# A change to a kernel

A Trainium2 kernel in raw Bass. Each change is traced through the code before it is run; then its result is given, and at the end why.

## The inputs

From the reference program:

~~~python
kernel_name = 'mk_conv_seq_d2_conv_nchw512_80eca2'
~~~

The reference program's inputs, by name, type and shape:

~~~text
x: float32 [8, 512, 32, 32]
L0_conv_Wq: float32 [512, 512]
L0_conv_bq: float32 [512]
L0_conv_Wk: float32 [512, 512]
L0_conv_bk: float32 [512]
L0_conv_Wv: float32 [512, 512]
L0_conv_bv: float32 [512]
L0_conv_Wo: float32 [512, 512]
L0_conv_bo: float32 [512]
L0_conv_gamma: float32 [512]
L0_conv_beta: float32 [512]
L1_conv_gamma: float32 [512]
L1_conv_beta: float32 [512]
L1_conv_w_qkv: float32 [1536, 512]
L1_conv_b_qkv: float32 [1536]
L1_conv_w_proj: float32 [512, 512]
L1_conv_b_proj: float32 [512]
~~~

## The kernel

This version passes the check below. Parts that the changes do not touch are left out, as marked.

~~~python
from contextlib import ExitStack
import numpy as np
import concourse.bass as bass
from concourse import mybir
F32 = mybir.dt.float32
F32R = mybir.dt.float32r
BF16 = mybir.dt.bfloat16
ALU = mybir.AluOpType
ACT = mybir.ActivationFunctionType
AX_X = mybir.AxisListType.X
B, C, N = 8, 512, 1024
P = 128
HEADS = 8
D = C // HEADS
CT = C // P
NT = N // P
HALF = 512
NH = N // HALF
GROUPS = 32
GC = C // GROUPS
EPS = 1e-5
XT_SLOTS = 4
SLOTS = 3
GRAN = 16
HI, LO = 0, 1
THREE = ((HI, HI), (HI, LO), (LO, HI))
class Arena:
    def __init__(self, tensor, size):
        self.tensor, self.size, self.at = tensor, size, 0
    def take(self, *shape):
        n = int(np.prod(shape))
        assert self.at + n <= self.size, (self.at, n, self.size)
        view = self.tensor[:, self.at:self.at + n]
        self.at += n
        if len(shape) > 1:
            names = "abcdef"[:len(shape)]
            view = view.rearrange(f"p ({' '.join(names)}) -> p {' '.join(names)}",
                                  **dict(zip(names[1:], shape[1:])))
        return view
def f(ap):
    return ap.bitcast(F32)
def build(nc, x, wq_t, wv_t, wk, wo_t, bq0, bv0, bk0, bo0, gamma0, beta0, gamma1, beta1, w1, bqkv1, bproj1, out):
    y_dram = nc.dram_tensor("y_dram", [B, C, N], F32).ap()
    xn_dram = nc.dram_tensor("xn_dram", [B, P, 2, CT, N], F32R).ap()
    w1_dram = nc.dram_tensor("w1_dram", [GRAN, P, 2, CT, P], F32R).ap()
# ... lines 46 to 48 left out
    def rows(w):
        return w.rearrange("(j p) m -> p j m", p=P)
    def column(v):
        return v.rearrange("(j p) -> p j", p=P)
    with ExitStack() as ctx:
        def sb(name, shape, dt):
            return ctx.enter_context(nc.sbuf_tensor(name, shape, dt))
        def sem(name):
            return ctx.enter_context(nc.semaphore(name))
        R_SIZE, A_SIZE = 265 * 128, 64 * 256
# ... lines 59 to 83 left out
        q_hl, k_hl = r1.take(2, 2, N), r1.take(2, 2, N)
        mx = r1.take(N)
        ones_r = r1.take(P)
        hid = r1.take(2, CT, N)
# ... lines 88 to 97 left out
        SMALL = 676
# ... lines 99 to 101 left out
        ones64 = s.take(D)
        max2 = s.take(2, NT, NH)
        max_cols = s.take(2, D)
        mean_var = s.take(CT, B, 2)
# ... lines 106 to 124 left out
        psum = [ctx.enter_context(nc.psum_tensor(f"psum{i}", [P, 2, HALF], F32)) for i in range(4)]
        def bank(i):
            return psum[i // 2][:, i % 2, :]
        w_loaded = [sem("w_loaded0"), sem("w_loaded1")]
        consts_loaded = sem("consts_loaded")
# ... lines 130 to 173 left out
        q_free = [sem("q_free0"), sem("q_free1")]
        k_copied = sem("k_copied")
        k_step = sem("k_step")
        v_first_full, v_first_done = sem("v_first_full"), sem("v_first_done")
        sums_full, sums_copied = sem("sums_full"), sem("sums_copied")
        sums_inverted = sem("sums_inverted")
        turn_full, turn_read = sem("turn_full"), sem("turn_read")
        next_norm_ready = sem("next_norm_ready")
        xn_made = sem("xn_made")
        xn_hi_done = sem("xn_hi_done")
        xn_lo_done = sem("xn_lo_done")
        xn_split = sem("xn_split")
        xn_stored = [sem("xn_stored0"), sem("xn_stored1")]
        xn_loaded = sem("xn_loaded")
        work_full = sem("work_full")
        work_free = sem("work_free")
        qk_hi_done = sem("qk_hi_done")
        max_ready = sem("max_ready")
        scores_full = sem("scores_full")
        probs_ready = sem("probs_ready")
        pv_done = sem("pv_done")
        sum_step = sem("sum_step")
        last_sums = sem("last_sums")
        o_ready = sem("o_ready")
        o_normed = sem("o_normed")
        hid_hi_done = sem("hid_hi_done")
        hid_lo_done = sem("hid_lo_done")
        res_loaded = sem("res_loaded")
        res_scaled = sem("res_scaled")
        out_stored = [sem("out_stored0"), sem("out_stored1")]
        block = ctx.enter_context(nc.Block())
        T0, U0, A0, RING0 = NT, NT + CT, NT + 2 * CT, NT + 3 * CT
        G_S, T_S, U_S, A_S, SPLITS = NT, NT + CT, NT + 2 * CT, NT + 3 * CT, NT + 4 * CT
        G0 = [min(g, CT - 2) * P for g in range(CT)]
        AHEAD = 3
        U_STEPS = 5
        def ring_bank(t):
            return bank(4 + t % 4)
        def k_bank(half):
            return psum[2 * half][:, 1 - half]
        def q_bank(half):
            return psum[3 - half][:, half]
        PAIRS = CT
        QK, MAXES = 2 * NH, NT * NH
        Q_OF, K_OF = 0, 1
        QK_ORDER = ((K_OF, 0), (K_OF, 1), (Q_OF, 0), (Q_OF, 1))
        K_STEPS, K_COPIES = 2, 3
        WORK0 = 2 * MAXES
        NEXT = 2 * MAXES
        WORK = PAIRS * NEXT + NT + CT * NH
        assert WORK % 2 == 0 and WORK0 % 2 == 0
        def qk_used(b, p):
            return (b * PAIRS + p + 2) * QK
        def proj_used(b, t, last):
            before = (PAIRS - 1) * NEXT if last else PAIRS * NEXT + NT
            return b * WORK + (WORK0 + before + t)
        FIRST_MADE = NH * CT
        STORED = CT // 2 * 2 * 16
        ONE = 1
        ADDS = 2 * (NT - 1)
        PIECES = 2 * CT
        NORMED0 = HID0 = ONE + NH
        def slot_row(i):
            return i - SLOTS if i >= SLOTS else NT - SLOTS + (i - NT) % SLOTS
        def proj_tiles(last):
            if last:
                return [(o, half) for half in range(NH) for o in range(CT)]
            return [(o, half) for o in range(CT) for half in range(NH)]
        SCALE = 1.0 / float(np.sqrt(D))
        LAST_SUMS = ONE + (B * PAIRS - 1) * ADDS
        class Tally:
            def __init__(self):
                self.base, self.n, self.started = 0, 0, False
            def start(self, b):
                self.base, self.n, self.started = b * WORK, WORK0, True
            def next(self):
                self.n += 1
                return self.base + self.n, bank(6 + self.n % 2)
            def next_pair(self):
                self.n += 2
                return self.base + self.n
            def upto(self, n=0):
                return self.base + self.n - n
        def mirror(part, i):
            n = CT - 1 - i
            of = bank(part)[:, 0:n * P].rearrange("p (g c) -> p g c", c=P)
            return gs[:, part, i + 1:CT, i * P:(i + 1) * P], of
        @block.sync
        def _(sp):
            for h in range(NH):
                sp.dma_start(x32[:, :, h * HALF:(h + 1) * HALF], x_v[0, :, :, h * HALF:(h + 1) * HALF]).then_inc(x_loaded[h], 16)
            weights = (wv_t, wq_t, wo_t, wk)
            for w in range(2):
                sp.dma_start(w32[:, w], rows(weights[w])).then_inc(w_loaded[w], 16)
            for i, (to, of) in enumerate((
                    (bias_rows[:, 0], bq0.rearrange("(a n) -> a n", a=1).to_broadcast([P, C])),
                    (bias_rows[:, 1], bv0.rearrange("(a n) -> a n", a=1).to_broadcast([P, C])))):
                sp.dma_start(to, of).then_inc(consts_loaded, 16)
            for to, of in ((bo_c, bo0), (bk_c, bk0), (g0_c, gamma0), (b0_c, beta0), (g1_c, gamma1), (b1_c, beta1),
                           (bp_c, bproj1), (bqkv_c, bqkv1)):
# ... lines 274 to 278 left out
            def store_y(b):
                for h in range(NH):
                    sp.wait_ge(y_ready, b * NH * CT + (h + 1) * CT)
                    sp.dma_start(y_v[b, :, :, h * HALF:(h + 1) * HALF], y32[:, h]).then_inc(y_stored[h], 16)
            def x_free(b):
                sp.wait_ge(x_lo_done, (b + 1) * CT)
                sp.wait_ge(ring_full, b * RING0 + NT)
# ... lines 286 to 297 left out
            def pieces(first, n):
                return f(w1_dram[first:first + n].rearrange("g p a j m -> p g (a j m)"))
            def load_stream(slot, first):
                sp.dma_start(f(w_s[:, slot].rearrange("p g a j m -> p g (a j m)")), pieces(first, 2)).then_inc(ws_loaded[slot], 16)
            def load_y(tb, first=False):
                if not first:
                    sp.wait_ge(xn_stored[1], (tb - 1) * STORED)
                sp.dma_start(y_row, y_v[tb, :, 0]).then_inc(y_loaded[0], 16)
# ... lines 306 to 311 left out
            for half in out_stored:
                sp.sem_inc(half, ONE)
            load_y(1, True)
            sp.wait_ge(qk_hi_done, QK)
            load_stream(1, 4)
            def batch1(b, last, stage):
                sp.wait_ge(qk_hi_done, qk_used(b, 0))
                load_stream(0, 6)
                sp.wait_ge(qk_hi_done, qk_used(b, 1))
                load_stream(1, 10 if last else 0)
                if stage:
                    load_y(b + 2)
                sp.wait_ge(qk_hi_done, qk_used(b, 2))
                load_stream(0, 8)
                if not last:
                    for half in xn_stored:
                        sp.wait_ge(half, (b + 1) * STORED)
                    sp.dma_start(f(xn), f(xn_dram[b + 1])).then_inc(xn_loaded, 16)
                    sp.wait_ge(qk_hi_done, qk_used(b, 3))
                    load_stream(1, 10)
                sp.wait_ge(pv_done, ONE + (b + 1) * PAIRS * NT)
                if last:
                    sp.wait_ge(sum_step, LAST_SUMS + NT - 1)
                    sp.wait_ge(last_sums, NT - 1)
                else:
                    sp.wait_ge(sum_step, ONE + (b + 1) * PAIRS * ADDS)
                sp.dma_start(res32, y_v[b]).then_inc(res_loaded, 16)
                for o in range(CT):
                    sp.wait_ge(work_free, proj_used(b, proj_tiles(last).index((o, NH - 1)) + 1, last))
                    sp.dma_start(out_v[b, :, o], res32[:, o]).then_inc(out_stored[o // 2], 16)
                    if not last and o % 2:
                        load_stream(o // 2, 2 + o // 2 * 2)
# ... lines 344 to 350 left out
        def _(pool):
# ... lines 352 to 359 left out
            mid = eye_wide[:, C - P:C]
            pool.affine_select(out=mid, in_=mid, compare_op=ALU.not_equal, fill=1.0, base=0,
                               pattern=[[-1, P]], channel_multiplier=1).then_inc(pool_step, 1)
            pool.wait_ge(pool_step, 8)
            pool.affine_select(out=eye, in_=eye, compare_op=ALU.not_equal, fill=1.0, base=0,
                               pattern=[[-1, P]], channel_multiplier=1).then_inc(pool_step, 1)
            for h in range(2):
                pool.wait_ge(pool_step, 9 + h)
                pool.affine_select(out=mask[D * h:D * h + 32, :, :], in_=mask[D * h:D * h + 32, :, :],
                                   compare_op=ALU.not_equal, fill=-1.0, base=0,
                                   pattern=[[-1, NT], [0, P]], channel_multiplier=1).then_inc(pool_step, 1)
            blocks = group_avg.rearrange("p (g c) -> p g c", c=GC)
            pool.wait_ge(pool_step, 11)
            pool.affine_select(out=blocks, in_=blocks, compare_op=ALU.is_ge, fill=0.0, base=0,
                               pattern=[[-GC, P // GC], [0, GC]], channel_multiplier=1).then_inc(pool_step, 1)
            pool.wait_ge(pool_step, 12)
            pool.affine_select(out=blocks, in_=blocks, compare_op=ALU.is_ge, fill=0.0, base=GC - 1,
                               pattern=[[GC, P // GC], [0, GC]], channel_multiplier=-1).then_inc(pool_step, 1)
            pool.wait_ge(pool_step, 13)
            pool.sem_inc(consts_ready, 1)
            with pool.Fori(0, GRAN) as g:
                pool.dma_start(gran32, w1[g]).then_inc(gran_loaded, 16)
# ... lines 382 to 387 left out
                pool.wait_ge(gran_stored, g * 16 + 16)
            pool.sem_inc(sum_step, ONE)
            pool.wait_ge(y_full, B * NH * CT)
            pool.memset(f(ones_r), 1.0).then_inc(pads_ready, 1)
            def split_rows(tb):
                pool.dma_start(p_sum, y_v[tb, :, 1:3]).then_inc(y_loaded[1], 16)
                for j in range(CT):
                    pool.wait_ge(xn_hi_done, FIRST_MADE + (tb - 1) * CT + j + 1)
                    pool.tensor_tensor(raw[j].bitcast(F32R), raw[j], f(hi_slot[:, j % 2]), ALU.subtract).then_inc(xn_split, 1)
                    pool.wait_ge(xn_split, (tb - 1) * CT + j + 1)
                    pool.dma_start(f(xn_dram[tb, :, HI, j]), f(hi_slot[:, j % 2])).then_inc(xn_stored[j % 2], 16)
                    pool.dma_start(f(xn_dram[tb, :, LO, j]), raw[j]).then_inc(xn_stored[j % 2], 16)
                    if j == 0:
                        pool.wait_ge(xn_stored[0], (tb - 1) * STORED + STORED // 2)
                        pool.dma_start(y_row, y_v[tb, :, 3]).then_inc(y_loaded[2], 16)
            pool.wait_ge(norm_ready, 1)
            split_rows(1)
            def batch1(b, last, stage):
                for half in xn_stored:
                    pool.wait_ge(half, (b if last else b + 1) * STORED)
                for p in range(PAIRS):
                    last_pair = last and p == PAIRS - 1
                    pairs = b * PAIRS + p
                    for i in range(1, NT):
                        for half in range(1 if last_pair else NH):
                            cols = slice(half * HALF, (half + 1) * HALF)
                            if i == 1 and half == 0:
                                pool.wait_ge(sums_full, ONE + pairs)
                            pool.wait_ge(probs_ready, ONE + pairs * 2 * NT + 2 * i + half + 1)
                            pool.wait_ge(sum_step, ONE + pairs * ADDS + (i - 1 if last_pair else 2 * (i - 1) + half))
                            pool.tensor_tensor(p_sum[:, :, cols], probs[:, 0, :, cols] if i == 1 else p_sum[:, :, cols],
                                               probs[:, i % SLOTS, :, cols], ALU.add).then_inc(sum_step, 1)
                if stage:
                    pool.wait_ge(sums_full, ONE + (b + 1) * PAIRS)
                    split_rows(b + 2)
# ... lines 423 to 427 left out
        def _(act):
            def hi(to, of):
                act.activation(to, of, ACT.Copy).then_inc(hi_done, 1)
            def w_hi(w):
                act.wait_ge(w_loaded[w % 2], 16 * (w // 2 + 1))
                act.activation((w_v, w_q, w_o, w_k)[w][:, HI], w32[:, w % 2], ACT.Copy).then_inc(w_hi_done, 1)
            def xt_hi(b, n, first=False):
                act.wait_ge(ring_full, b * RING0 + n + 1)
                if not first or n >= XT_SLOTS:
                    act.wait_ge(xt_used, b * NT + n - XT_SLOTS + 1)
                hi(xt[:, n % XT_SLOTS, HI], ring_bank(n))
            def batch(b, first, last):
                for n in range(0 if first else AHEAD, NT):
                    xt_hi(b, n, first)
                    if 3 <= n < 3 + CT:
                        if n == 3:
                            for h in range(NH):
                                act.wait_ge(x_loaded[h], b * 16 + 16)
                            if not first:
                                act.wait_ge(y_full, b * NH * CT)
                        act.activation(xs[:, HI, n - 3], x32[:, n - 3], ACT.Copy).then_inc(x_hi_done, 1)
                    if first and n in (3, 5):
                        w_hi(n // 2 - 1)
# ... lines 451 to 453 left out
                for i in range(2):
                    act.wait_ge(mirror_full, b * 4 + 2 * i + 1)
                    act.activation(*mirror(HI, i), ACT.Copy).then_inc(mirror_hi_done, 1)
                if first:
                    w_hi(2)
# ... lines 459 to 482 left out
            batch(B - 1, False, True)
            work = Tally()
            def norm_first(u):
                j, half = u % CT, u // CT
                cols = slice(half * HALF, (half + 1) * HALF)
                act.wait_ge(xn_made, u + 1)
                act.activation(xn[:, HI, j, cols], y_first[:, j, cols], ACT.Copy).then_inc(xn_hi_done, 1)
            def norm_row(tb, j, scale, bias):
                made = FIRST_MADE + (tb - 1) * CT + j + 1
                act.wait_ge(y_loaded[(0, 1, 1, 2)[j]], tb * 16)
                act.activation(raw[j], raw[j], ACT.Identity, scale=scale, bias=bias).then_inc(xn_made, 1)
                act.wait_ge(xn_made, made)
                if j >= 2:
                    act.wait_ge(xn_stored[j % 2], (tb - 1) * STORED + STORED // 2)
                act.activation(hi_slot[:, j % 2], raw[j], ACT.Copy).then_inc(xn_hi_done, 1)
            def q_hi(pair, par, i, made):
                half = QK_ORDER[i][1]
                act.wait_ge(q_full[half], made + 1)
                act.activation(q_hl[:, par, HI, half * HALF:(half + 1) * HALF], q_bank(half), ACT.Identity,
                               bias=bqkv_c[:, pair:pair + 1]).then_inc(qk_hi_done, 1)
            def k_copies(pair, i, made):
                half = QK_ORDER[i][1]
                ps = k_bank(half)
                act.wait_ge(k_full[half], made + 1)
                act.activation(k_hi[half], ps, ACT.Identity,
                               bias=bqkv_c[:, CT + pair:CT + pair + 1]).then_inc(qk_hi_done, 1)
                if half == 0:
                    if not isinstance(made, int):
                        act.wait_ge(k_free[1], made)
                    act.activation(k_raw[:, 0:P], ps[:, 0:P], ACT.Identity, scale=0.0, bias=nbk_c[:, pair:pair + 1])
                else:
                    act.wait_ge(k_free[0], made + 1)
                    act.wait_ge(k_copied, made * K_COPIES + 1)
                    act.activation(k_raw[:, 0:P], k_raw[:, HALF:HALF + P], ACT.Copy).then_inc(k_copied, 1)
                    act.wait_ge(k_copied, made * K_COPIES + 2)
                act.activation(k_raw[:, P:P + HALF], ps, ACT.Copy).then_inc(k_copied, 1)
            def qk_hi(pair, par, i, made):
                if QK_ORDER[i][0] == K_OF:
                    k_copies(pair, i, made)
                else:
                    q_hi(pair, par, i, made)
            def copy_sums(b, p):
                pairs = b * PAIRS + p
                act.wait_ge(o_normed, NORMED0 + pairs * NH)
                act.wait_ge(sums_full, ONE + pairs + 1)
                act.activation(recip, psum[1][:, :, :], ACT.Copy).then_inc(sums_copied, 1)
            def hid_hi(b, pair, h):
                cols = slice(h * HALF, (h + 1) * HALF)
                act.wait_ge(o_normed, NORMED0 + b * PAIRS * NH + pair * NH + h + 1)
                act.activation(hid[:, HI, pair, cols], o32s[:, pair % 2, cols], ACT.Identity,
                               bias=bqkv_c[:, 2 * CT + pair:2 * CT + pair + 1]).then_inc(hid_hi_done, 1)
            for i, (v, root) in enumerate(((bn_var, bn_scale), (gn_in, gn_tmp))):
                act.wait_ge(var_ready, i + 1)
                act.activation(root, v, ACT.Sqrt).then_inc(root_ready, 1)
            act.activation(unused, eye[:, 0:CT], ACT.Exp)
            act.sem_inc(probs_ready, ONE)
            act.sem_inc(o_ready, ONE)
            act.sem_inc(sums_copied, ONE)
            act.wait_ge(norm_ready, 1)
            for u in range(FIRST_MADE):
                norm_first(u)
            for i in range(QK):
                qk_hi(0, 0, i, 0)
            for i in range(NT):
                act.wait_ge(v_first_full, i + 1)
                act.activation(v_t[:, i], bank(i % CT), ACT.Copy).then_inc(v_first_done, 1)
                if i % 2:
                    norm_row(1, i // 2, xn_scale[:, i // 2, 1:2], xn_bias[:, i // 2, 1:2])
            def batch1(b, last, stage):
                work.start(b)
                for p in range(PAIRS):
                    more = p < PAIRS - 1 or not last
                    par, pairs = (p + 1) % 2, b * PAIRS + p
                    for i in range(QK):
                        if more:
                            qk_hi((p + 1) % PAIRS, par, i, pairs + 1)
                        if p and i == 2:
                            copy_sums(b, p - 1)
                        if p >= 2 and i == 2:
                            for h in range(NH):
                                hid_hi(b, p - 2, h)
                    for i in range(NT):
                        before = slot_row(i)
                        for half in range(NH):
                            cols = slice(half * HALF, (half + 1) * HALF)
                            act.wait_ge(scores_full, pairs * 2 * NT + 2 * i + half + 1)
                            if i < SLOTS and p == 0:
                                if i == 0 and half == 0:
                                    act.wait_ge(pv_done, ONE + pairs * NT)
                                    act.wait_ge(sum_step, ONE + pairs * ADDS)
                                if i < NH and half == 0:
                                    act.wait_ge(out_stored[i], ONE + b * CT // 2 * 16)
                                if i == SLOTS - 1 and half == 0:
                                    for stored in xn_stored:
                                        act.wait_ge(stored, (b if last else b + 1) * STORED)
                            elif i < SLOTS:
                                if half == 0:
                                    act.wait_ge(pv_done, ONE + (pairs - 1) * NT + before + 1)
                                act.wait_ge(sum_step, ONE + (pairs - 1) * ADDS + 2 * (before - 1) + half + 1)
                            else:
                                if half == 0:
                                    act.wait_ge(pv_done, ONE + pairs * NT + before + 1)
                                if more:
                                    act.wait_ge(sum_step, ONE + pairs * ADDS + 2 * (max(before, 1) - 1) + half + 1)
                                else:
                                    act.wait_ge((sum_step, last_sums)[half], (LAST_SUMS, 0)[half] + max(before, 1))
                            act.activation(probs[:, i % SLOTS, :, cols], psum[half][:, :, :], ACT.Exp,
                                           scale=SCALE).then_inc(probs_ready, 1)
                        if p and not more and i in (2, 3):
                            hid_hi(b, p - 1, i - 2)
                    if more:
                        for _ in range(MAXES):
                            work.next_pair()
                    act.wait_ge(hid_lo_done, ONE + pairs * NH)
                    act.wait_ge(pv_done, ONE + (pairs + 1) * NT)
                    act.activation(o32s[:, p % 2], psum[2][:, :, :].rearrange("p a n -> p (a n)"), ACT.Copy).then_inc(o_ready, 1)
                if not last:
                    for h in range(NH):
                        hid_hi(b, PAIRS - 2, h)
                def norm_rows(js):
                    for j in js:
                        norm_row(b + 2, j, next_norm[:, 0, j:j + 1], next_norm[:, 1, j:j + 1])
                if stage:
                    act.wait_ge(sum_step, ONE + (b * PAIRS + PAIRS - 1) * ADDS + 2 * (2 * SLOTS - 1))
                    act.wait_ge(next_norm_ready, 2 * b + 2)
                    norm_rows(range(1))
                if not last:
                    copy_sums(b, PAIRS - 1)
                for h in range(NH):
                    hid_hi(b, PAIRS - 1, h)
                act.wait_ge(res_loaded, (b + 1) * 16)
# ... lines 614 to 623 left out
        def _(dve):
            def split_w(w):
                to = (w_v, w_q, w_o, w_k)[w]
                dve.wait_ge(w_hi_done, w + 1)
                dve.tensor_tensor(to[:, LO], w32[:, w % 2], f(to[:, HI]), ALU.subtract).then_inc(w_lo_done, 1)
            dve.wait_ge(consts_ready, 1)
            FIRST, STEPS = 4, 2 * CT + 1
            def lo(to, of, hi_part):
                dve.tensor_tensor(to, of, f(hi_part), ALU.subtract).then_inc(lo_done, 1)
            def xt_lo(b, n):
                dve.wait_ge(hi_done, b * SPLITS + n + 1)
                to = xt[:, n % XT_SLOTS]
                lo(to[:, LO], ring_bank(n), to[:, HI])
            def batch_stats(b):
                for j in range(CT):
                    dve.bn_aggr(mean_var[:, j, b], stats[:, j, b * NH:(b + 1) * NH].rearrange("p a k -> p (a k)")).then_inc(stats_ready, 1)
            def batch(b, first, last):
                for n in range(0 if first else AHEAD, NT):
                    xt_lo(b, n)
                    j = n - 3
                    if 0 <= j < CT:
                        if j == 0:
                            dve.wait_ge(x_summed, b * (CT + 2))
                            for h in range(NH):
                                dve.wait_ge(x_loaded[h], b * 16 + 16)
                        dve.reduce_sum(s_col[:, j:j + 1], x32[:, j], AX_X).then_inc(x_summed, 1)
                        dve.wait_ge(x_hi_done, b * CT + j + 1)
                        dve.tensor_tensor(xs[:, LO, j], x32[:, j], f(xs[:, HI, j]), ALU.subtract).then_inc(x_lo_done, 1)
# ... lines 652 to 674 left out
                def t_lo(o):
                    dve.wait_ge(hi_done, b * SPLITS + T_S + o + 1)
                    lo(ts[:, LO, o], stage32[:, o % 2], ts[:, HI, o])
                for o in range(CT):
                    dve.wait_ge(ring_full, b * RING0 + T0 + o + 1)
                    if not first or o >= 2:
                        dve.wait_ge(lo_done, b * SPLITS + (T_S + o - 1 if o >= 2 else 0))
                    dve.scalar_tensor_tensor(out=stage32[:, o % 2], in0=bias_rows[:, 1], scalar=s_col[:, o:o + 1],
# ... lines 683 to 716 left out
                def a_lo(g):
                    dve.wait_ge(hi_done, b * SPLITS + A_S + g + 1)
                    lo(a_s[:, LO, g], stage32[:, g % 2], a_s[:, HI, g])
# ... lines 720 to 737 left out
                for h in range(NH):
                    for o in range(CT):
                        dve.wait_ge(y_ready, b * NH * CT + h * CT + o + 1)
                        if first or last:
                            to = stats[:, o, b * NH + h, :]
                        else:
# ... lines 744 to 753 left out
            def then(ins):
                nonlocal steps
                steps += 1
                ins.then_inc(dve_step, 1)
                dve.wait_ge(dve_step, steps)
            def invert(root, v, tmp):
                then(dve.reciprocal(root, root))
                then(dve.tensor_tensor(tmp, root, root, ALU.mult))
                then(dve.tensor_tensor(tmp, tmp, v, ALU.mult))
                then(dve.tensor_scalar(tmp, tmp, -0.5, 1.5, ALU.mult, ALU.add))
                then(dve.tensor_tensor(root, root, tmp, ALU.mult))
            def wide(v):
                return v.unsqueeze(2).to_broadcast([P, CT, B])
            dve.wait_ge(y_counted, B * NH * CT)
            for j in range(CT):
# ... lines 769 to 798 left out
            dve.tensor_tensor(xn_bias, xn_bias, wide(b1_c), ALU.add).then_inc(norm_ready, 1)
            work = Tally()
            def q_lo(pair, par, i, made):
                half = QK_ORDER[i][1]
                cols = slice(half * HALF, (half + 1) * HALF)
                dve.wait_ge(qk_hi_done, made * QK + i + 1)
                dve.scalar_tensor_tensor(out=q_hl[:, par, LO, cols], in0=q_bank(half), scalar=bqkv_c[:, pair:pair + 1],
                                         in1=f(q_hl[:, par, HI, cols]), op0=ALU.add,
                                         op1=ALU.subtract).then_inc(q_free[half], 1)
            def k_steps(par, i, made):
                half = QK_ORDER[i][1]
                ps, old = k_bank(half), k_raw[:, 0:HALF]
                cols = slice(half * HALF, (half + 1) * HALF)
                hi, lo = k_hl[:, par, HI, cols], k_hl[:, par, LO, cols]
                count = (made * NH + half) * K_STEPS
                dve.wait_ge(k_copied, made * K_COPIES + 1 + 2 * half)
                dve.tensor_tensor(hi, ps, old, ALU.subtract).then_inc(k_step, 1)
                dve.wait_ge(k_step, count + 1)
                dve.tensor_tensor(old, old, f(hi), ALU.add).then_inc(k_step, 1)
                dve.wait_ge(k_step, count + 2)
                dve.tensor_tensor(lo, ps, old, ALU.subtract).then_inc(k_free[half], 1)
            def qk_lo(pair, par, i, made):
                if QK_ORDER[i][0] == K_OF:
                    k_steps(par, i, made)
                else:
                    q_lo(pair, par, i, made)
            def max_tile(m):
                n = work.next_pair()
                half, tile = m // NT, m % NT
                dve.wait_ge(work_full, n)
                dve.reduce_max(max2[:, :, tile, half], psum[3][:, :, :], AX_X).then_inc(work_free, 2)
            def max_join():
                dve.wait_ge(work_free, work.upto())
                dve.reduce_max(max_cols[:, :, 0:NT], max2, AX_X).then_inc(max_ready, 1)
            def max_rows(pairs):
                dve.wait_ge(turn_full, pairs + 1)
                dve.wait_ge(scores_full, pairs * 2 * NT)
                dve.tensor_tensor(mx.rearrange("p (j t) -> p j t", j=NT), psum[0][:, 0, 0:P].unsqueeze(1).to_broadcast([P, NT, P]),
                                  mask[:, :, :], ALU.mult).then_inc(turn_read, 1)
            def v_tile(b, i):
                n, ps = work.next()
                dve.wait_ge(work_full, n)
                if i == 0:
                    dve.wait_ge(pv_done, ONE + b * PAIRS * NT)
                dve.tensor_copy(v_t[:, i], ps).then_inc(work_free, 1)
            def invert_sums(b, p, first, n):
                pairs = b * PAIRS + p
                if first == 0:
                    dve.wait_ge(sums_copied, ONE + pairs + 1)
                for piece in range(first, first + n):
                    part = recip[:, piece // CT, piece % CT * P:(piece % CT + 1) * P]
                    dve.reciprocal(part, part).then_inc(sums_inverted, 1)
            def invert_last(h):
                pairs = (B - 1) * PAIRS + PAIRS - 1
                if h == 0:
                    dve.wait_ge(sums_full, ONE + pairs + 1)
                    dve.wait_ge(o_normed, NORMED0 + pairs * NH)
                dve.reciprocal(recip[:, h], psum[1][:, h]).then_inc(sums_inverted, CT)
            def normalise(b, p, h):
                pairs = b * PAIRS + p
                cols = slice(h * HALF, (h + 1) * HALF)
                if h == 0:
                    dve.wait_ge(o_ready, ONE + pairs + 1)
                dve.wait_ge(sums_inverted, pairs * PIECES + (h + 1) * CT)
                o32 = o32s[:, p % 2, cols]
                dve.tensor_tensor(o32, o32, recip[:, h], ALU.mult).then_inc(o_normed, 1)
            def add_last(i, pairs):
                if i == 1:
                    dve.wait_ge(sums_full, ONE + pairs)
                dve.wait_ge(probs_ready, ONE + pairs * 2 * NT + 2 * i + 2)
                if i > 1:
                    dve.wait_ge(last_sums, i - 1)
                cols = slice(HALF, N)
                dve.tensor_tensor(p_sum[:, :, cols], probs[:, 0, :, cols] if i == 1 else p_sum[:, :, cols],
                                  probs[:, i % SLOTS, :, cols], ALU.add).then_inc(last_sums, 1)
            def hid_lo(b, pair, h):
                cols = slice(h * HALF, (h + 1) * HALF)
                dve.wait_ge(hid_hi_done, b * PAIRS * NH + pair * NH + h + 1)
                dve.scalar_tensor_tensor(out=hid[:, LO, pair, cols], in0=o32s[:, pair % 2, cols],
                                         scalar=bqkv_c[:, 2 * CT + pair:2 * CT + pair + 1],
                                         in1=f(hid[:, HI, pair, cols]), op0=ALU.add, op1=ALU.subtract).then_inc(hid_lo_done, 1)
            dve.sem_inc(hid_lo_done, HID0)
            dve.sem_inc(o_normed, NORMED0)
            dve.wait_ge(norm_ready, 1)
            dve.wait_ge(y_first_loaded, 16)
            for u in range(NH * CT + 1):
                if u < NH * CT:
                    j, cols = u % CT, slice(u // CT * HALF, (u // CT + 1) * HALF)
                    dve.tensor_scalar(y_first[:, j, cols], y_first[:, j, cols], xn_scale[:, j, 0:1], xn_bias[:, j, 0:1],
                                      ALU.mult, ALU.add).then_inc(xn_made, 1)
                if u:
                    j, cols = (u - 1) % CT, slice((u - 1) // CT * HALF, ((u - 1) // CT + 1) * HALF)
                    dve.wait_ge(xn_hi_done, u)
                    dve.tensor_tensor(xn[:, LO, j, cols], y_first[:, j, cols], f(xn[:, HI, j, cols]), ALU.subtract).then_inc(xn_lo_done, 1)
            for i in range(QK):
                qk_lo(0, 0, i, 0)
            for m in range(MAXES):
                max_tile(m)
            max_join()
            def batch1(b, last, stage):
                work.start(b)
                for p in range(PAIRS):
                    more = p < PAIRS - 1 or not last
                    par, pairs = (p + 1) % 2, b * PAIRS + p
                    def next_qk(i):
                        if more:
                            qk_lo((p + 1) % PAIRS, par, i, pairs + 1)
                    max_rows(pairs)
                    next_qk(0)
                    if p >= 2:
                        for h in range(NH):
                            normalise(b, p - 2, h)
                    next_qk(1)
                    next_qk(2)
                    if p >= 2:
                        for h in range(NH):
                            hid_lo(b, p - 2, h)
                    if p == 0 and stage:
                        dve.wait_ge(xn_hi_done, FIRST_MADE + (b + 1) * CT)
                        for i, of in enumerate((xn_scale, xn_bias)):
                            dve.tensor_copy(next_norm[:, i], of[:, :, bass.ds(b + 2, 1)].rearrange("p j a -> p (j a)")).then_inc(next_norm_ready, 1)
                    if more:
                        if p == 0:
                            dve.wait_ge(max_ready, pairs + 1)
                        for m in range(MAXES):
                            max_tile(m)
                            if m == 0:
                                next_qk(3)
                            if p and m % 2:
                                invert_sums(b, p - 1, m // 2, 1)
                        max_join()
                    else:
                        invert_sums(b, p - 1, 0, PIECES)
                        for h in range(NH):
                            normalise(b, p - 1, h)
                        for i in range(1, NT):
                            add_last(i, pairs)
                            if i in (4, 5):
                                hid_lo(b, p - 1, i - 4)
                if last:
                    for h in range(NH):
                        invert_last(h)
                        normalise(b, PAIRS - 1, h)
                        hid_lo(b, PAIRS - 1, h)
                else:
                    for h in range(NH):
                        normalise(b, PAIRS - 2, h)
                    for i in range(NT):
                        v_tile(b + 1, i)
# ... lines 948 to 957 left out
                for t, (o, half) in enumerate(proj_tiles(last)):
                    n, ps = work.next()
                    cols = slice(half * HALF, (half + 1) * HALF)
                    dve.wait_ge(work_full, n)
                    dve.wait_ge(res_scaled, b * CT + o + 1)
                    dve.tensor_tensor(res32[:, o, cols], ps, res32[:, o, cols], ALU.add).then_inc(work_free, 1)
            with nc.Fori(0, B - 2, engines=[dve.engine], hint_back_edge=True) as b:
                batch1(b, False, True)
# ... lines 966 to 968 left out
        def _(pe):
            def product(to, pairs):
                for i, (w, m) in enumerate(pairs):
                    last = pe.matmul(to, w, m, start=(i == 0), stop=(i == len(pairs) - 1))
                return last
            def transpose_x(b, n, first=False):
                if n % (NT // NH) == 0:
                    pe.wait_ge(x_loaded[n // (NT // NH)], b * 16 + 16)
                if n >= 4 or not first:
                    pe.wait_ge(lo_done, b * SPLITS + n - 3)
                for j in range(CT):
                    last = pe.transpose(ring_bank(n)[:, j * P:(j + 1) * P], x32[:, j, n * P:(n + 1) * P], eye)
                last.then_inc(ring_full, 1)
            def four_tiles(to, split0, bank_free, stationary, moving, done):
                def step(o, j):
                    for i, (w, m) in enumerate(THREE):
                        last = pe.matmul(to(o), stationary(w, j, o), moving(m, j), start=(j == 0 and i == 0),
                                         stop=(j == CT - 1 and i == 2))
                    return last
                for j in range(2):
                    pe.wait_ge(lo_done, split0 + j + 1)
# ... lines 990 to 997 left out
            def batch(b, first, last_batch):
# ... lines 999 to 1014 left out
                for n in range(NT):
# ... lines 1016 to 1018 left out
                    if n == NT - 1:
                        pe.sem_inc(xt_used, 1)
                if first:
                    pe.wait_ge(w_lo_done, 1)
                def transpose_g(part, i):
                    to = mirror(part, i)[1]
                    for k in range(i + 1, CT):
                        last = pe.transpose(to[:, k - i - 1], f(gs[:, part, i, k * P:(k + 1) * P]), eye)
                    return last
                def t_product(o, j):
                    for i, (w, m) in enumerate(THREE):
                        last = pe.matmul(ring_bank(T0 + o), gs[:, w, j, o * P:(o + 1) * P], w_v[:, m, j],
                                         start=(j == 0 and i == 0), stop=(j == CT - 1 and i == 2))
                    return last
                pe.wait_ge(lo_done, b * SPLITS + G_S + 1)
                transpose_g(HI, 0).then_inc(mirror_full, 1)
# ... lines 1035 to 1090 left out
                def c_read(o):
                    if o == 3:
                        pe.wait_ge(c_ready, b + 1)
# ... lines 1094 to 1107 left out
            for i, of in enumerate((x1_mean, gn_in)):
                pe.wait_ge(gn_moved, i + 1)
                pe.matmul(bank(6 + i)[:, 0:CT * B], group_avg, of.rearrange("p j b -> p (j b)"),
                          start=True, stop=True).then_inc(gn_averaged, 1)
            work = Tally()
            def next_tile():
                n, ps = work.next()
                if work.started or work.n > 2:
                    pe.wait_ge(work_free, n - 2)
                return ps
            def qk_tile(slot, i, before=lambda j: None):
                of, half = QK_ORDER[i]
                cols = slice(half * HALF, (half + 1) * HALF)
                to = (q_bank, k_bank)[of](half)
                for j in range(CT):
                    before(j)
                    for k, (w, m) in enumerate(THREE):
                        last = pe.matmul(to, w_s[:, slot, of, w, j], xn[:, m, j, cols], start=(j == 0 and k == 0),
                                         stop=(j == CT - 1 and k == 2))
                last.then_inc((q_full, k_full)[of][half], 1)
            def max_tile(par, m):
                half, tile = m // NT, m % NT
                n = work.next_pair()
                if work.started or m:
                    pe.wait_ge(work_free, n - 2)
                for h in range(2):
                    rows_ = slice(h * D, (h + 1) * D)
                    last = pe.matmul(psum[3][:, h], q_hl[rows_, par, HI, tile * P:(tile + 1) * P],
                                     k_hi[half][rows_, :], start=True, stop=True)
                last.then_inc(work_full, 2)
            def max_turn(pairs):
                pe.wait_ge(max_ready, pairs + 1)
                pe.transpose(psum[0][:, 0, 0:P], max_cols.rearrange("p h t -> p (h t)"), eye).then_inc(turn_full, 1)
            def v_tile(i):
                product(next_tile(), [(xn[:, m, j, i * P:(i + 1) * P], w_v1[:, :, w, j])
                                      for j in range(CT) for w, m in THREE]).then_inc(work_full, 1)
            def scores(pairs, par, i, more):
                keys = slice(i * P, (i + 1) * P)
                for half in range(NH):
                    cols = slice(half * HALF, (half + 1) * HALF)
                    pe.wait_ge(probs_ready, ONE + pairs * 2 * NT + (2 * (i - 1) + half + 1 if i else 0))
                    if i == 0 and half == 0:
                        pe.wait_ge(turn_read, pairs + 1)
                        if more:
                            pe.wait_ge(k_free[0], pairs + 2)
                    if i == 0 and half == 1:
                        pe.wait_ge(sums_copied, ONE + pairs)
                    terms = [(k_hl[:, par, k, keys], q_hl[:, par, q, cols]) for k, q in ((HI, HI), (LO, HI), (HI, LO))]
                    if i == 0:
                        terms.append((ones_r, mx[:, cols]))
                    for t, (k, q) in enumerate(terms):
                        for h in range(2):
                            rows_ = slice(h * D, (h + 1) * D)
                            last = pe.matmul(psum[half][:, h], k[rows_], q[rows_], start=(i == 0 and t == 0),
                                             stop=(t == len(terms) - 1), skip_group_check=(i > 0))
                    last.then_inc(scores_full, 1)
            def weigh(b, p, i, more):
                pairs = b * PAIRS + p
                for half in range(NH):
                    pe.wait_ge(probs_ready, ONE + pairs * 2 * NT + 2 * i + half + 1)
                    if i == 0 and half == 0:
                        pe.wait_ge(o_ready, ONE + pairs)
                        if more:
                            pe.wait_ge(k_free[1], pairs + 2)
                            pe.wait_ge(q_free[1], pairs + 2)
                    for h in range(2):
                        head = slice((2 * p + h) * D, (2 * p + h + 1) * D)
                        last = pe.matmul(psum[2][h * D:(h + 1) * D, half], v_t[:, i, head],
                                         probs[:, i % SLOTS, h, half * HALF:(half + 1) * HALF], start=(i == 0), stop=(i == NT - 1))
                last.then_inc(pv_done, 1)
            def sums(pairs, last=False):
                pe.wait_ge(probs_ready, ONE + (pairs + 1) * 2 * NT)
                if last:
                    pe.wait_ge(sum_step, LAST_SUMS + NT - 1)
                    pe.wait_ge(last_sums, NT - 1)
                else:
                    pe.wait_ge(sum_step, ONE + (pairs + 1) * ADDS)
                for half in range(NH):
                    for h in range(2):
                        last = pe.matmul(psum[1][h * D:(h + 1) * D, half], ones64, p_sum[:, h, half * HALF:(half + 1) * HALF],
                                         start=True, stop=True)
                last.then_inc(sums_full, 1)
# ... lines 1190 to 1217 left out
            def batch1(b, last):
                work.start(b)
                loads = b * ((PAIRS + 2) // 2)
                for p in range(PAIRS):
                    more = p < PAIRS - 1 or not last
                    par, pairs = p % 2, b * PAIRS + p
                    def next_qk(i):
                        if more:
                            if i == 0:
                                slot = p % 2
                                pe.wait_ge(ws_loaded[slot], (loads + p // 2 + 1 + slot) * 16)
                                if p == PAIRS - 1:
                                    pe.wait_ge(xn_loaded, (b + 1) * 16)
                            if i == 1:
                                pe.wait_ge(o_ready, ONE + pairs)
                            if i == 2:
                                pe.wait_ge(work_free, work.upto())
                            qk_tile(p % 2, i)
                    made = [0]
                    def next_max():
                        m = made[0]
                        made[0] += 1
                        if more:
                            if m == 0:
                                pe.wait_ge(qk_hi_done, (pairs + 2) * QK - 1)
                                pe.wait_ge(q_free[0], pairs + 2)
                            if m == 1:
                                pe.wait_ge(qk_hi_done, (pairs + 2) * QK)
                            max_tile(1 - par, m)
# ... lines 1247 to 1272 left out
                for t, (o, half) in enumerate(proj_tiles(last)):
# ... lines 1274 to 1280 left out
                    product(next_tile(), [(w_s[:, slot, piece, w, j], hid[:, m, j, cols])
                                          for j in range(CT) for w, m in THREE]).then_inc(work_full, 1)
            with nc.Fori(0, B - 1, engines=[pe.engine], hint_back_edge=True) as b:
                batch1(b, False)
            batch1(B - 1, True)
def kernel(**inputs):
# ... lines 1287 to 1306 left out
    for name, v in host.items():
        v = _np.ascontiguousarray(v)
        arrays[name] = v
        args.append(nc.dram_tensor(name, v.shape, _mybir.dt.from_np(v.dtype), kind="ExternalInput").ap())
    args.append(nc.dram_tensor("out", (B, C, N), F32, kind="ExternalOutput").ap())
# ... lines 1312 to 1315 left out
~~~

## The check

Each version is built for the chip and then run in the instruction-level simulator with its race detector on. The run must end, and the outputs must be finite and agree with the reference within bounds. A version can fail by a data race, a semaphore race, a deadlock, NaN or inf, wrong values, a read of memory that it has not written, or a refusal by the build. The simulator fills memory that was never written with NaN and refuses most reads of bytes that still belong to an earlier tile.

## Change 1, to the kernel above

~~~diff
--- before.py
+++ after.py
@@ -189,6 +189,7 @@
         work_free = sem("work_free")
         qk_hi_done = sem("qk_hi_done")
         max_ready = sem("max_ready")
+        max_copied, max_reduced = sem("max_copied"), sem("max_reduced")
         scores_full = sem("scores_full")
         probs_ready = sem("probs_ready")
         pv_done = sem("pv_done")
@@ -215,6 +216,7 @@
             return psum[3 - half][:, half]
         PAIRS = CT
         QK, MAXES = 2 * NH, NT * NH
+        COPIED = tuple(range(3, MAXES - 2, 2))
         Q_OF, K_OF = 0, 1
         QK_ORDER = ((K_OF, 0), (K_OF, 1), (Q_OF, 0), (Q_OF, 1))
         K_STEPS, K_COPIES = 2, 3
@@ -252,6 +254,10 @@
             def next_pair(self):
                 self.n += 2
                 return self.base + self.n
+            def pair(self, m):
+                return self.base + self.n + 2 * (m + 1)
+            def skip(self, pairs):
+                self.n += 2 * pairs
             def upto(self, n=0):
                 return self.base + self.n - n
         def mirror(part, i):
@@ -526,6 +532,11 @@
                 act.wait_ge(o_normed, NORMED0 + pairs * NH)
                 act.wait_ge(sums_full, ONE + pairs + 1)
                 act.activation(recip, psum[1][:, :, :], ACT.Copy).then_inc(sums_copied, 1)
+            def copy_max(pairs, m):
+                act.wait_ge(work_full, work.pair(m))
+                act.wait_ge(max_reduced, ONE + pairs * len(COPIED) + COPIED.index(m))
+                act.activation(mx.rearrange("p (h n) -> p h n", h=2), psum[3][:, :, :], ACT.Copy).then_inc(max_copied, 1)
+                act.sem_inc(work_free, 2)
             def hid_hi(b, pair, h):
                 cols = slice(h * HALF, (h + 1) * HALF)
                 act.wait_ge(o_normed, NORMED0 + b * PAIRS * NH + pair * NH + h + 1)
@@ -563,6 +574,8 @@
                                 hid_hi(b, p - 2, h)
                     for i in range(NT):
                         before = slot_row(i)
+                        if more and 2 * i - 1 in COPIED:
+                            copy_max(pairs, 2 * i - 1)
                         for half in range(NH):
                             cols = slice(half * HALF, (half + 1) * HALF)
                             act.wait_ge(scores_full, pairs * 2 * NT + 2 * i + half + 1)
@@ -591,8 +604,7 @@
                         if p and not more and i in (2, 3):
                             hid_hi(b, p - 1, i - 2)
                     if more:
-                        for _ in range(MAXES):
-                            work.next_pair()
+                        work.skip(MAXES)
                     act.wait_ge(hid_lo_done, ONE + pairs * NH)
                     act.wait_ge(pv_done, ONE + (pairs + 1) * NT)
                     act.activation(o32s[:, p % 2], psum[2][:, :, :].rearrange("p a n -> p (a n)"), ACT.Copy).then_inc(o_ready, 1)
@@ -823,12 +835,17 @@
                 else:
                     q_lo(pair, par, i, made)
             def max_tile(m):
-                n = work.next_pair()
                 half, tile = m // NT, m % NT
-                dve.wait_ge(work_full, n)
+                dve.wait_ge(work_full, work.pair(m))
                 dve.reduce_max(max2[:, :, tile, half], psum[3][:, :, :], AX_X).then_inc(work_free, 2)
-            def max_join():
+            def copied_max(pairs, m):
+                half, tile = m // NT, m % NT
+                dve.wait_ge(max_copied, pairs * len(COPIED) + COPIED.index(m) + 1)
+                dve.reduce_max(max2[:, :, tile, half], f(mx).rearrange("p (h n) -> p h n", h=2), AX_X).then_inc(max_reduced, 1)
+            def max_join(copied):
+                work.skip(MAXES)
                 dve.wait_ge(work_free, work.upto())
+                dve.wait_ge(max_reduced, copied)
                 dve.reduce_max(max_cols[:, :, 0:NT], max2, AX_X).then_inc(max_ready, 1)
             def max_rows(pairs):
                 dve.wait_ge(turn_full, pairs + 1)
@@ -878,6 +895,7 @@
                                          scalar=bqkv_c[:, 2 * CT + pair:2 * CT + pair + 1],
                                          in1=f(hid[:, HI, pair, cols]), op0=ALU.add, op1=ALU.subtract).then_inc(hid_lo_done, 1)
             dve.sem_inc(hid_lo_done, HID0)
+            dve.sem_inc(max_reduced, ONE)
             dve.sem_inc(o_normed, NORMED0)
             dve.wait_ge(norm_ready, 1)
             dve.wait_ge(y_first_loaded, 16)
@@ -894,7 +912,7 @@
                 qk_lo(0, 0, i, 0)
             for m in range(MAXES):
                 max_tile(m)
-            max_join()
+            max_join(ONE)
             def batch1(b, last, stage):
                 work.start(b)
                 for p in range(PAIRS):
@@ -921,12 +939,16 @@
                         if p == 0:
                             dve.wait_ge(max_ready, pairs + 1)
                         for m in range(MAXES):
+                            if m in COPIED:
+                                continue
                             max_tile(m)
                             if m == 0:
                                 next_qk(3)
-                            if p and m % 2:
+                            if m - 1 in COPIED:
+                                copied_max(pairs, m - 1)
+                            if p and (m == 1 or m and m % 2 == 0):
                                 invert_sums(b, p - 1, m // 2, 1)
-                        max_join()
+                        max_join(ONE + (pairs + 1) * len(COPIED))
                     else:
                         invert_sums(b, p - 1, 0, PIECES)
                         for h in range(NH):
~~~

### Trace

1. The diff, hunk by hunk.
- Semaphores `max_copied` and `max_reduced` are added.
- `COPIED = tuple(range(3, MAXES - 2, 2))` is added.
- `Tally` gains `pair(m)` and `skip(pairs)`.
- Activation gains `copy_max`: it reads `psum[3]` (banks 6 and 7), writes `mx`, and increments `max_copied` and `work_free`.
- The scores loop calls `copy_max(pairs, 2 * i - 1)`, and the tally loop becomes `work.skip(MAXES)`.
- Vector `max_tile` waits on `work.pair(m)`; `copied_max` reads `mx` into `max2`; `max_join` gains a wait on `max_reduced`.
- `max_reduced` is seeded with ONE, and the prologue calls `max_join(ONE)`.
- The Vector loop skips the copied tiles, and `invert_sums` moves.

2. Counts. MAXES = NT * NH = 16, so COPIED = (3, 5, 7, 9, 11, 13), six tiles. Activation reaches them at i = 2..7, and i = 1 gives 1, which is not in the tuple. Vector runs `max_tile` for 0, 1, 2, 4, 6, 8, 10, 12, 14, 15 and `copied_max` after 4, 6, ..., 14 for tiles 3 to 13. Together that is 16 tiles, each once.

3. Tally values. In pair 0 of batch 0, base is 0 and n is WORK0 = 32. `pair(0)` = 34, `pair(3)` = 40, `pair(15)` = 64. The tensor engine's `next_pair()` gives 34, 40 and 64 for the same tiles. After `skip(16)` n is 64 on both readers. In the prologue n starts at 0, `pair(15)` = 32, and `max_join(ONE)` skips to 32. The last pair of the last batch skips nothing on any engine. The counts agree.

4. `max_reduced`. Seed 1. For pairs = 0, `copy_max` of tile 3 waits for 1, tile 5 for 2, tile 13 for 6; the join waits for 1 + 6 = 7. For pairs = 1, tile 3 waits for 7. `max_copied` reaches 1 for the first read and 6 for the last. Each target is exactly the preceding reader's or writer's count. This closes.

5. Does any other reader or writer of `mx` collide? `scores` reads `mx[:, cols]` only at i == 0. Activation has passed `scores_full` for i = 0, both halves, and for i = 1 before the copy at i = 2, so those reads have finished. The next `max_rows` writes `mx` on Vector after `max_join`, which waited for all six `max_reduced` increments, and those follow the `max_copied` waits. Between copies, the `max_reduced` wait holds the next write until the previous read is done. The buffer is ordered.

6. Shapes and legality. `mx` holds N = 1024 elements per partition, seen as 2 by 512, and `psum[3]` is 2 by 512. `copied_max` writes `[P, 2]` into `max2[:, :, tile, half]`, as `max_tile` does. Activation may read PSUM and write SBUF. The values may lose bits if `mx` is a rounded type (the line allocating it is left out), but they serve only as a softmax shift applied alike to numerator and sum. No wrong value follows.

7. `invert_sums` pieces: m = 1 gives piece 0; m = 2, 4, ..., 14 give pieces 1 to 7. Eight pieces equal PIECES = 8, none twice. Piece 0 still performs the wait on `sums_copied`, and Activation runs `copy_sums` in its QK loop before any copy of a maximum. Complete.

8. Can two engines' increments of `work_free` meet one wait wrongly? The tensor engine's `max_tile` waits for `n - 2` each time: tile 3 (n = 40) waits for 38, given by Vector for tile 2; tile 4 (n = 42) waits for 40, given by Activation for tile 3. Vector frees tile 4 only after `work_full` reaches 42, which the tensor engine produces after seeing 40. The increments therefore alternate through the tensor engine, and no count is ambiguous.

9. Deadlock. `copy_max` of tile 5 at i = 3 needs the reduction of tile 3, which Vector does after `max_tile(4)`; tile 4 needs only Activation's free of tile 3. No cycle among these. Where the tensor engine calls `next_max` among `scores` and `weigh` is left out, so whether tile 2i - 1 is issued before it needs exponentials of step i cannot be read. The question stays open.

10. Does `work_free` from Activation mean that the copy has finished reading banks 6 and 7? The lines are `act.activation(mx..., psum[3][:, :, :], ACT.Copy).then_inc(max_copied, 1)` and then `act.sem_inc(work_free, 2)`. The copy's completion increment goes to `max_copied`; nothing on Activation waits on `max_copied` before the separate increment. The Trainium skill, PSUM page, states that the sequencer waits only for earlier instructions to be dispatched, so an increment placed on a trailing sequencer instruction may fire while the engine instruction is in flight; the page puts a completion signal on the producing instruction or on a drain.

11. Trip with tile 3, pairs = 0. `work_full` reaches 40 and Activation dispatches the copy of 1024 elements per partition. `sem_inc` raises `work_free` from 38 to 40 at once. The tensor engine's `pe.wait_ge(work_free, n - 2)` for tile 4, n = 42, is met, and `pe.matmul(psum[3][:, h], ..., start=True, stop=True)` overwrites bank 6 and then 7 while the copy is reading them.

12. Does another wait hold tile 4 back? The other waits in `next_max` are on `qk_hi_done` and `q_free`, at m 0 and 1. `max_copied` is waited on only by Vector, and the tensor engine's waits for tile 4 do not depend on that. Some `probs_ready` wait might fall between tiles 3 and 4 in the left-out lines. The exponentials of step 2 come after the copy on Activation, but a wait on step 1's exponentials covers nothing. The same gap repeats for tiles 5, 7, 9, 11 and 13, and a covering wait before each successor would have to name a later exponential. In contrast, Vector's `max_tile` attaches `.then_inc(work_free, 2)` to the reduction itself, and Pool's `consts_ready` increment is preceded by `pool.wait_ge(pool_step, 13)`. Here neither form is present.

13. Weighing. Counts, `mx` reuse and piece coverage close. The deadlock question rests on unseen lines and has no printed evidence. The early release of `psum[3]` is in printed code and met at the first copied tile: an Activation read and a tensor engine write of the same banks with no completion order. The expected first failure is a data race on PSUM, before any value is compared.

Verdict before the run: it fails with a data race (chance of passing: 10 in 100).

### Result

The version failed with a data race.

~~~text
PsumBankConflict: PSUM bank conflict (core 0): PE WRITE(psum3) and the earlier Activation READ(psum3) both use PSUM bank 6, partitions 0-31, and nothing orders them: the earlier instruction is Activation instruction #356 and engine PE is only synchronized with Activation instructions through #355.
Prior Instruction I-1746 : ACT Activation wait:S[max_reduced]>=R[Activation_tmp_1743] out=[dt.float32r@r_all_set+24576:[[33920, 128], [1, 1024]]] in=[dt.float32@psum3_set:[[1024, 128], [1, 1024]], 0, 1, 0] func=ActivationFunctionType.Copy  update:S[max_copied]++1
Current Instruction I-7548 :  PE Matmult wait:S[work_free]>=R[PE_tmp_7545] out=[dt.float32@psum3_set:[[1024, 128], [1, 512]]] in=[dt.float32r@u3_set:[[512, 64], [1, 512]], dt.float32r@r_all_set+18944:[[33920, 64], [1, 128]]] start_tensor_calc=True stop_tensor_calc=True tile_size=(64, 128) tile_position=(0, 0) 
~~~

## Trying a fix

Steps 10 and 11 found this fault: Activation #356 is the `psum3` copy, whose update is `max_copied`, while the PE Matmult waits only on `work_free`, raised separately. The repair must put copy completion before that release; a `max_copied` wait does so and keeps Vector's signal.

~~~diff
--- before.py
+++ after.py
@@ -537,4 +537,5 @@
                 act.wait_ge(max_reduced, ONE + pairs * len(COPIED) + COPIED.index(m))
                 act.activation(mx.rearrange("p (h n) -> p h n", h=2), psum[3][:, :, :], ACT.Copy).then_inc(max_copied, 1)
+                act.wait_ge(max_copied, pairs * len(COPIED) + COPIED.index(m) + 1)
                 act.sem_inc(work_free, 2)
             def hid_hi(b, pair, h):
~~~

The wait targets run from 1 to 6 in pair 0 and from 7 in pair 1, each met by the copy just issued, so `work_free` now follows the read for all six tiles. The wait depends on Activation's own copy alone and closes no new cycle. The counts of `work_free` and `max_reduced` stay as they were. The remaining risk is the order of `next_max` in left-out lines, which could still hide a deadlock. Chance of passing: 85 in 100.

The patched version passed the check.

The passing run confirms the cause and the forecast's count of targets. The patch cures the fault: `work_free` now rises only after the copy's completion count. No part of the change is lost. Activation gives up going on while its copy is in flight. The try's "must put copy completion before that release" is too strict: a wait on `max_copied` in the tensor engine's `max_tile`, before it writes the tile after a copied one, would also order the pair. That form was not run. The feared deadlock did not appear; the patched version was not run on a chip.

## Why change 1 failed

The rule is in the Trainium skill's PSUM page, as step 10 says: a completion increment goes on the producing engine instruction and not on a bare trailing sequencer instruction, because the sequencer waits only until earlier instructions are dispatched. The page also allows the increment on a drain instruction, and the patched run shows that a sequencer increment after a wait for that completion serves as well.

Before the change every release of a maximum tile was attached to its read: `dve.reduce_max(...).then_inc(work_free, 2)`.

The fault could also show on a chip: the page measures overlapping TensorE writes and ScalarE reads of one bank and quadrant as `PSUM_COLLISION`, mostly with wrong data read. This kernel on a chip: not run.

The trace in hindsight. The trace's forecast was right, and for the real cause. Steps 10 and 11 decided it.

Step 6 is false where it says "the line allocating it is left out": `mx = r1.take(N)` is printed, and only the type of `r1` is missing. The message gives float32r. The recounts of 16 tiles, 38, 40 and 42, `max_reduced` 1 to 7 and eight pieces hold.

Step 9 left deadlock open because the calls of `next_max` are left out. The patched version keeps the same copied tiles and places, so its run closes that doubt in the simulator. Step 12 rested partly on those lines too; the message shows that no other wait covered the pair. The trace named no second fault, and the passing run showed none.

To carry over. When a separate sequencer increment signals that an engine instruction's read or write is over, check that it follows a wait for that instruction's completion. Otherwise put the increment on the instruction itself or on a drain, or let the consumer wait for the completion count.
